# A change to a kernel

A Trainium2 kernel in Tile. Each change is traced through the code before it is run; then its result is given, and at the end why.

## The inputs

From the reference program:

~~~python
kernel_name = 'mk_conv_preact_d2_conv_nchw256_f8a961'
def setup_inputs(seed: int = 0):
    np.random.seed(seed)
    _w = jnp.asarray
    def _rec_inputs():
        import jax
        import jax.numpy as jnp
        _gk = jax.random.key(seed)
        x = -0.0002928 + 1 * jax.random.normal(jax.random.fold_in(_gk, 1), (4, 256, 64, 64), jnp.float32)
        return x
    x = _rec_inputs()
    def _L0_conv_setup():
        import jax, jax.numpy as jnp
        import numpy as np
        from jax import lax
        NUM_HEADS = 8
        HEAD_DIM = 32
        DIM = NUM_HEADS * HEAD_DIM
        SR = 2
        B, H, W = (4, 64, 64)
        key = jax.random.key(seed)
        ks = jax.random.split(key, 6)
        x = jax.random.normal(ks[0], (B, DIM, H, W), dtype=jnp.float32)
        Wq = jax.random.normal(ks[1], (DIM, DIM), dtype=jnp.float32) * (1.0 / np.sqrt(DIM))
        Wk = jax.random.normal(ks[2], (DIM, DIM, SR, SR), dtype=jnp.float32) * (1.0 / np.sqrt(DIM * SR * SR))
        Wv = jax.random.normal(ks[3], (DIM, DIM, SR, SR), dtype=jnp.float32) * (1.0 / np.sqrt(DIM * SR * SR))
        rel_h = jax.random.normal(ks[4], (1, NUM_HEADS, HEAD_DIM, 1, H // SR), dtype=jnp.float32)
        rel_w = jax.random.normal(ks[5], (1, NUM_HEADS, HEAD_DIM, W // SR, 1), dtype=jnp.float32)
        return {'x': x, 'Wq': Wq, 'Wk': Wk, 'Wv': Wv, 'rel_h': rel_h, 'rel_w': rel_w}
    _L0_conv_all = _L0_conv_setup()
    _L0_conv_in = {k: v for k, v in _L0_conv_all.items() if k in ('Wq', 'Wk', 'Wv', 'rel_h', 'rel_w', )}
    del _L0_conv_all
    def _L1_conv_setup():
        import jax, jax.numpy as jnp
        import numpy as np
        from jax import lax
        DIM = 256
        NUM_HEADS = 8
        AREA = 4
        HEAD_DIM = DIM // NUM_HEADS
        def _conv1x1(x, w, b):
            return jnp.einsum('bchw,oc->bohw', x, w) + b[None, :, None, None]
        def _dwconv7(x, w, b):
            y = lax.conv_general_dilated(x, w, window_strides=(1, 1), padding=[(3, 3), (3, 3)], dimension_numbers=('NCHW', 'OIHW', 'NCHW'), feature_group_count=x.shape[1])
            return y + b[None, :, None, None]
        key = jax.random.key(seed)
        ks = jax.random.split(key, 7)
        B, C, H, W = (4, DIM, 64, 64)
        x = jax.random.normal(ks[0], (B, C, H, W), dtype=jnp.float32)
        s = 0.02
        w_qkv = jax.random.normal(ks[1], (3 * C, C), dtype=jnp.float32) * s
        b_qkv = jnp.zeros((3 * C,), dtype=jnp.float32)
        w_pe = jax.random.normal(ks[2], (C, 1, 7, 7), dtype=jnp.float32) * s
        b_pe = jnp.zeros((C,), dtype=jnp.float32)
        w_proj = jax.random.normal(ks[3], (C, C), dtype=jnp.float32) * s
        b_proj = jnp.zeros((C,), dtype=jnp.float32)
        return {'x': x, 'w_qkv': w_qkv, 'b_qkv': b_qkv, 'w_pe': w_pe, 'b_pe': b_pe, 'w_proj': w_proj, 'b_proj': b_proj}
    _L1_conv_all = _L1_conv_setup()
    _L1_conv_in = {k: v for k, v in _L1_conv_all.items() if k in ('w_qkv', 'b_qkv', 'w_pe', 'b_pe', 'w_proj', 'b_proj', )}
    del _L1_conv_all
    return {
        "x": x,
        "L0_conv_Wq": _L0_conv_in["Wq"],
        "L0_conv_Wk": _L0_conv_in["Wk"],
        "L0_conv_Wv": _L0_conv_in["Wv"],
        "L0_conv_rel_h": _L0_conv_in["rel_h"],
        "L0_conv_rel_w": _L0_conv_in["rel_w"],
        "L1_conv_w_qkv": _L1_conv_in["w_qkv"],
        "L1_conv_b_qkv": _L1_conv_in["b_qkv"],
        "L1_conv_w_pe": _L1_conv_in["w_pe"],
        "L1_conv_b_pe": _L1_conv_in["b_pe"],
        "L1_conv_w_proj": _L1_conv_in["w_proj"],
        "L1_conv_b_proj": _L1_conv_in["b_proj"],
    }
~~~

## The kernel

This version passes the check below. Parts that the changes do not touch are left out, as marked.

~~~python
from collections import deque
from contextlib import ExitStack
import concourse.bass as bass
import concourse.tile as tile
from concourse import mybir
from concourse.masks import make_identity
from concourse._compat import with_exitstack
FP = mybir.dt.float32
I32 = mybir.dt.int32
AF = mybir.ActivationFunctionType
ALU = mybir.AluOpType
AX = mybir.AxisListType
P = 128
B, C, HH, WW = 4, 256, 64, 64
N = HH * WW
CT = C // P
NH, HD = 8, 32
NAREA = 4
TA = N // NAREA
RA = HH // NAREA
MK = 1024
NKT = MK // P
CH = 512
NCH = N // CH
RC = CH // WW
HALO = 3
RH = HH // 2
PW = WW + 2 * HALO
RP = RA + 2 * HALO
XP = WW + 8
TY, TX, NY, XT, NP, TC = 16, 2, 4, WW // 2 + 4, 88, 8
BY, BX = 2 * 16 + 5, 2 + 7
NTAP = 49
EPS = 1e-5
# ... lines 35 to 42 stand in the diff
    tc: tile.TileContext,
    x: bass.AP,
    wq0: bass.AP,
    wk0: bass.AP,
    wv0: bass.AP,
    relh: bass.AP,
    relw: bass.AP,
    wqkv: bass.AP,
    bqkv: bass.AP,
    wpe: bass.AP,
    bpe: bass.AP,
    wproj: bass.AP,
    bproj: bass.AP,
    out: bass.AP,
    bad: bass.AP,
):
    nc = tc.nc
    V, S, G, T = nc.vector, nc.scalar, nc.gpsimd, nc.tensor
    const = ctx.enter_context(tc.tile_pool(name="const", bufs=1))
    pool = ctx.enter_context(tc.tile_pool(name="work", bufs=1))
    psum = ctx.enter_context(tc.tile_pool(name="psum", bufs=1, space=bass.MemoryType.PSUM))
    dram = ctx.enter_context(tc.tile_pool(name="dram", bufs=1, space=bass.MemoryType.DRAM))
    xv = x.rearrange("b (t p) n -> b p t n", p=P)
    ov = out.rearrange("b (t p) n -> b p t n", p=P)
    xmid = [[dram.tile([P, CT, CH], FP, name=f"xmid_{b}_{c}") for c in range(NCH)] for b in range(B)]
    vala = [[dram.tile([4, HD, NH, 4 * TX, XT], FP, name=f"vala_{b}_{a}") for a in range(NAREA)] for b in range(B)]
    vals = [dram.tile([HH + 2 * HALO, TX, C, XT], FP, name=f"vals_{b}") for b in range(B)]
    conv = [dram.tile([C, HD, NY, WW // TX], FP, name=f"conv_{b}") for b in range(B)]
    bands = dram.tile([C // TC, BY, BX, TC], FP, name="bands")
    mats = [dram.tile([NP, 2, TY, TX * TC], FP, name=f"mats_{k}") for k in range(C // TC)]
    def chunk_tile(name):
        return pool.tile([P, CT, CH], FP, tag="chunk", name=name, bufs=6)
    def load_chunk(b, c, name):
# ... lines 76 to 82 stand in the diff
    wkv = const.tile([P, 2, CT, 4, C], FP, tag="wkv", name="wkv")
    wk0_sb, wv0_sb = wkv[:, 0], wkv[:, 1]
    wqkv_sb = const.tile([P, CT, 3, C], FP, name="wqkv_sb")
    wp_sb = const.tile([P, CT, C], FP, name="wp_sb")
    nc.sync.dma_start(wk0_sb, wk0.rearrange("(t p) k o -> p t k o", p=P))
    nc.sync.dma_start(wv0_sb, wv0.rearrange("(t p) k o -> p t k o", p=P))
    nc.sync.dma_start(wq0_sb, wq0.rearrange("(t p) o -> p t o", p=P))
    relh_sb = const.tile([P, CT, 32], FP, name="relh_sb")
    relw_sb = const.tile([P, CT, 32], FP, name="relw_sb")
    nc.sync.dma_start(relh_sb, relh.rearrange("(t p) j -> p t j", p=P))
    nc.sync.dma_start(relw_sb, relw.rearrange("(t p) j -> p t j", p=P))
    nc.sync.dma_start(wqkv_sb, wqkv.rearrange("(t p) k o -> p t k o", p=P))
    nc.sync.dma_start(wp_sb, wproj.rearrange("(t p) o -> p t o", p=P))
# ... lines 96 to 107 left out
    G.affine_select(
        out=gmat, in_=gmat, compare_op=ALU.is_ge, fill=0.0, base=7,
        pattern=[[8, P // 8], [0, 8]], channel_multiplier=-1,
    )
    gmat = gmat.rearrange("p g e -> p (g e)")
    neghalf = const.tile([P, CT], FP, name="neghalf")
    G.memset(neghalf, -0.5)
    ones = const.tile([P, HD], FP, name="ones")
    G.memset(ones, 1.0)
    eps = const.tile([P, 1], FP, name="eps")
    G.memset(eps, EPS)
    sums = const.tile([P, 2, len(BLOCKS) * UNITS], FP, name="sums")
    def product(out, lhsT, rhs, start, stop):
# ... lines 121 to 128 stand in the diff
        return psum.tile([P, CH], FP, tag="side", name=name, bufs=1)
    plan = {}
    def at(g, j, f):
        g, j = g + int(j // NKT), int(j % NKT)
        plan.setdefault((g, j), []).append(f)
    side = deque()
    now, last = [-1], len(BLOCKS) * UNITS * NKT
    def task(parts, f, *args):
        side.append([parts, f(*args)])
    def soon_tasks(tasks):
        for n, (parts, f, *args) in enumerate(tasks):
            side.insert(1 + n, [parts, f(*args)])
    def advance():
        side[0][0] -= 1
        next(side[0][1], None)
        if side[0][0] == 0:
            side.popleft()
    def need(made, key):
        while key not in made:
            advance()
        return made[key]
    stats, norms = {}, {}
    def stats_of(key):
        if key not in stats:
            stats[key] = pool.tile([P, CT, NCH, 6], FP, tag="st", name=f"st_{key[0]}{key[1]}", bufs=2)
        return stats[key]
    def plan_norm(key, g, j):
        name = f"{key[0]}{key[1]}"
        made = {}
        def aggregate():
            for tag, cols in (("mv", 2), ("gmean", 1), ("dev", 1), ("gvar", 1)):
                shape = [P, CT, cols] if cols > 1 else [P, CT]
                made[tag] = pool.tile(shape, FP, tag=tag, name=f"{tag}_{name}", bufs=2)
            mv = made["mv"]
            for t in range(CT):
# ... lines 164 to 177 stand in the diff
            shift, rstd = norm[:, 0, :], norm[:, 1, :]
            G.tensor_tensor(rstd, made["gvar"], neghalf, ALU.pow)
            G.tensor_tensor(shift, made["gmean"], rstd, ALU.mult)
            G.tensor_scalar(shift, shift, -1.0, None, ALU.mult)
            norms[key] = shift, rstd
        at(g, j, aggregate)
        at(g, j + 1, means)
        at(g, j + 3, variances)
    def normalize(key, dst, src, t, by_vector=False):
        shift, rstd = norms[key]
        if by_vector:
            V.tensor_scalar(dst, src, rstd[:, t : t + 1], shift[:, t : t + 1], ALU.mult, ALU.add)
            return
        S.activation(dst, src, AF.Identity, bias=shift[:, t : t + 1], scale=rstd[:, t : t + 1])
    qs, ks, vs, atts, dens, avs = {}, {}, {}, {}, {}, {}
    spare = []
    def k_tile(key):
# ... lines 195 to 230 stand in the diff
            return
        den_sb = pool.tile([P, CH], FP, tag="den", name="den_sb", bufs=1)
        few = pool.tile([P, 2, CH // HD], FP, tag="few", name="few", bufs=2)
        rows = dram.tile([4, CH], FP, tag="rows", name=f"rows_{g}", bufs=4)
        S.copy(den_sb, dens.pop(g))
        G.dma_start(rows, den_sb[0:P:HD, :])
        G.dma_start(few[:, 0, :], rows.rearrange("h (q n) -> (h q) n", n=CH // HD))
        made = {}
        def reciprocals():
            rb = made["rb"] = pool.tile([P, CH], FP, tag="rb", name="rb", bufs=1)
            recs = dram.tile([4, CH], FP, tag="recs", name=f"recs_{g}", bufs=4)
            V.reciprocal(few[:, 1, :], few[:, 0, :])
            V.tensor_reduce(sums[:, :, g], few, AX.X, ALU.add)
            G.dma_start(recs.rearrange("h (q n) -> (h q) n", n=CH // HD), few[:, 1, :])
            for h in range(4):
# ... lines 246 to 252 stand in the diff
            atts[key] = pool.tile([P, CT, CH], FP, tag="att", name="att_" + "_".join(map(str, key)), bufs=1)
        return atts[key]
    def plan_a(b, u, prep):
        key = ("A", b)
        early = prep - (5 if b else 0)
        areas = {}
        seen = {}
        def look(c):
            seen[c] = first[c] if b == 0 else load_chunk(b, c, "xs")
        def add_stats(c):
            for t in range(CT):
                V.bn_stats(out=stats_of(key)[:, t, c, :], in_=seen[c][:, t, :])
        taps = {}
        def load(a):
            areas[a] = [first[2 * a + half] if b == 0 else load_chunk(b, 2 * a + half, "xa") for half in range(2)]
        def make_taps(a, n):
# ... lines 269 to 272 left out
            normalize(
                key,
# ... lines 275 to 278 left out
            if n == 7:
                areas.pop(a)
        def make_k(a, qd):
            if "k" not in taps:
                taps["k"] = k_tile(key)
            k, ps = taps["k"], ps_side(f"k0ps_{b}_{a}_{qd}")[:, :256]
# ... lines 285 to 292 left out
            S.copy(k[:, qd, a * 256 : (a + 1) * 256], ps)
            if a == NAREA - 1:
                rows = k[:, qd, :].rearrange("p (i j) -> p i j", j=32)
                V.tensor_add(rows, rows, relh_sb[:, qd : qd + 1, :].to_broadcast([P, 32, 32]))
                V.tensor_add(rows, rows, relw_sb[:, qd, :].unsqueeze(2).to_broadcast([P, 32, 32]))
                if qd == 1:
                    ks[key] = k
        def make_v(a, m):
            if "v" not in taps:
                taps["v"] = v_tile(key)
            v, ps = taps["v"], ps_side(f"v0ps_{b}_{a}_{m}")[:, :C]
# ... lines 304 to 311 left out
            S.copy(v[:, 2 * a + m, :], ps)
            if a == NAREA - 1 and m == 1:
                vs[key] = v
        for c in range(NCH):
            at(early + c // 2, 4 * (c % 2), lambda c=c: look(c))
            at(early + c // 2, 4 * (c % 2) + 3, lambda c=c: add_stats(c))
        plan_norm(key, early + 4 if b != 1 else 0, 1)
        for a in range(NAREA):
            g = prep + (2 + 3.1 * a if b else 6 + 2.2 * a)
            at(0, int(NKT * (g - 1.6)), lambda a=a: load(a))
            for n in range(8):
                at(0, int(NKT * (g - 1.1)) + n, lambda a=a, n=n: make_taps(a, n))
            for n in range(2):
                at(0, int(NKT * (g + 0.6 * n)), lambda a=a, n=n: task(4, make_k, a, n))
                at(0, int(NKT * (g + 0.6 * n + 1.2)), lambda a=a, n=n: task(4, make_v, a, n))
# ... lines 327 to 329 left out
        def norm_chunk(c, t):
            normalize(key, hqs[c][:, t, :], hqs[c][:, t, :], t)
        def make_q(c, qd):
            if qd == 0:
                made_q[c] = pool.tile([P, 2, CH], FP, tag="q", name=f"q0_{b}_{c}", bufs=2)
            hq, ps = hqs[c], ps_side(f"q0ps_{b}_{c}_{qd}")
# ... lines 336 to 341 left out
            S.copy(made_q[c][:, qd, :], ps)
            if qd == 1:
                qs["A", b, c] = made_q.pop(c)
                hqs.pop(c)
# ... lines 346 to 349 left out
        def store_chunk(c):
            xc = xcs.pop(c)
# ... lines 352 to 354 left out
        for c in range(NCH):
# ... lines 356 to 364 left out
        return [
            (
                n % 2,
                lambda n=n: need(qs, ("A", b, n // 2))[:, n % 2, :],
                lambda: need(ks, key),
                lambda: need(vs, key),
                lambda n=n: att_of(("A", b, n // 2)),
            )
            for n in range(UNITS)
        ]
    def plan_b(b, u):
        key = ("B", b)
# ... lines 377 to 381 left out
        def norm(a, t):
            normalize(key, hs[a][:, t, :], hs[a][:, t, :], t)
        kvs, vcs = {}, {}
        def make_k(a, qd, half):
            if qd == 0 and half == 0:
                kvs["k"] = k_tile(("B", b, a))
            k, ps = kvs["k"], ps_side(f"k1ps_{b}_{a}_{qd}_{half}")
# ... lines 389 to 395 left out
            S.activation(
# ... lines 397 to 404 left out
        def make_v(a, n):
            if n == 0:
                kvs["v"] = v_tile(("B", b, a))
            v, vc = kvs["v"], vcs.pop((a, n))
            V.transpose(
                out=v[:, :, 2 * n * HD : 2 * (n + 1) * HD].rearrange("p j (h x) -> p h j x", h=2),
# ... lines 411 to 414 left out
        def make_q(c, qd):
            if qd == 0:
                kvs["q"] = pool.tile([P, 2, CH], FP, tag="q", name=f"q1_{b}_{c}", bufs=2)
            q, ps = kvs["q"], ps_side(f"q1ps_{b}_{c}_{qd}")
# ... lines 419 to 426 left out
            S.activation(q[:, qd, :], ps, AF.Identity, bias=bqkv_sb[:, 0, qd : qd + 1])
# ... lines 428 to 439 left out
        for c in range(NCH):
# ... lines 441 to 458 left out
        def add_conv(c, ts=range(CT)):
            cv, att = rest[c], atts["B", b, c]
            for t in ts:
                V.scalar_tensor_tensor(
                    by_column(cv[:, t, :]), by_column(cv[:, t, :]), bpe_sb[:, t : t + 1],
                    att[:, t, :].rearrange("p (q f) -> p q f", f=TX), ALU.add, ALU.add,
                )
        def project(c, to):
            cv, ps = rest[c], ps_side(f"ops_{b}_{c}_{to}")
            for t in range(CT):
                product(
                    ps, lhsT=wp_sb[:, t, to * P : (to + 1) * P], rhs=cv[:, t, :], start=(t == 0), stop=(t == CT - 1)
# ... lines 471 to 474 left out
            x_to = xm[:, to, :].rearrange("p (q f) -> p q f", f=TX)
            V.scalar_tensor_tensor(x_to, by_column(ps), bproj_sb[:, to : to + 1], x_to, ALU.add, ALU.add)
            if to == 1:
                rest.pop(c)
                nc.sync.dma_start(ov[b][:, :, c * CH : (c + 1) * CH], made_x.pop(c))
        def project_last(c):
            cv, xm, ps = rest[c], made_x[c], [ps_pair("ops")[:, 0, :] for _ in range(CT)]
            for t in range(CT):
                if t == CT - 1:
                    divide(len(units) - 1, units[-1])
                    add_conv(c, [t])
                    for n in range(2):
                        V.tensor_reduce(sums[:, n, len(units) - 1 :], spare[n], AX.X, ALU.add)
                for to in range(CT):
                    product(
# ... lines 490 to 496 stand in the diff
            count = ps_pair("count")[0:1, 0, 0:1]
            T.matmul(count, lhsT=least, rhs=ones[:, 0:1], start=True, stop=True)
            for to in range(CT):
                x_to = xm[:, to, :].rearrange("p (q f) -> p q f", f=TX)
                V.scalar_tensor_tensor(x_to, by_column(ps[to]), bproj_sb[:, to : to + 1], x_to, ALU.add, ALU.add)
                nc.sync.dma_start(ov[b][:, to, c * CH : (c + 1) * CH], xm[:, to, :])
                if to == 0:
                    V.tensor_scalar(bad, count, -1.0, float(P), ALU.mult, ALU.add)
        for c in range(NCH):
            g, j = u + 2 * c + 3, 5
            if b == B - 1 and c == NCH - 1:
                for t in range(CT):
                    at(g - 2, 2 + t, lambda c=c, t=t: load_rest(c, t))
# ... lines 510 to 512 left out
                continue
# ... lines 514 to 517 left out
            at(g, j + 2, lambda c=c: soon_tasks([(2, project, c, to) for to in range(CT)]))
        return [
# ... lines 520 to 526 left out
            for n in range(UNITS)
        ]
    def plan_zeros(g):
        def zeros():
            width = vals[0][0].rearrange("f c x -> (f c x)").shape[0] // P
            zero = pool.tile([P, max(3 * width, BY * BX * C // P)], FP, tag="rows", name="zero", bufs=2)
# ... lines 533 to 535 left out
            for b in range(B):
                for lo, hi in ((0, HALO), (HALO + HH, HH + 2 * HALO)):
                    nc.sync.dma_start(
                        vals[b][lo:hi].rearrange("r f c x -> (r f c x)").rearrange("(p n) -> p n", p=P),
                        zero[:, : (hi - lo) * width],
# ... lines 541 to 550 left out
        def matrices(k, dcs):
# ... lines 552 to 563 left out
            if TX + 5 in dcs:
                nc.sync.dma_start(mats[k], made.pop(k))
# ... lines 566 to 571 left out
    def plan_values(b, c, start):
# ... lines 573 to 578 left out
        def values(t):
# ... lines 580 to 583 left out
            ps = ps_side(f"vals_ps_{b}_{c}_{t}")
# ... lines 585 to 591 left out
            S.activation(
# ... lines 593 to 609 left out
        when = int(start * NKT)
# ... lines 611 to 616 left out
    shares = deque((b, k) for b in range(B) for k in range(C // TC))
    def load_share(must):
# ... lines 619 to 621 left out
        for c in range(NCH):
            if must:
                need(stored, (b, c))
            elif (b, c) not in stored:
                return
        shares.popleft()
        row, size = C * XT, TC * XT
# ... lines 629 to 633 left out
        else:
            band = pool.tile([NP, 2, TY, TX * TC], FP, tag="band", name=f"band_{b}_{k}", bufs=2)
            xs = pool.tile([NP, 2, NY, TC, XT], FP, tag="rows", name=f"rows_{b}_{k}", bufs=2)
# ... lines 637 to 647 left out
    def convolve(b, n):
        size = NY * WW // TX
        ps = ps_side(f"conv_ps_{b}_{n}")
        for k in range(2):
            band, xs = loaded.pop((b, 2 * n + k))
            for i in range(2):
                for half in range(2):
                    for m in range(4):
                        T.matmul(
                            ps[HD * m : HD * m + HD, (2 * k + i) * size : (2 * k + i + 1) * size].rearrange(
# ... lines 658 to 666 left out
        S.copy(out.rearrange("p i y -> p (i y)"), ps)
# ... lines 668 to 672 left out
    def plan_conv(b, n, start):
        when = int(start * NKT)
        room = 3 if b else 2
        for _ in range(room if n == 0 else 0):
            at(0, when - 8, lambda: len(loaded) < room and load_share(True))
        at(0, when, lambda: task(2, convolve, b, n))
    units = []
    for i, (layer, b) in enumerate(BLOCKS):
        u = i * UNITS
        if layer == "A":
            units += plan_a(b, u, u - UNITS)
            plan_norm(("B", b), u + UNITS + 1, 7)
        else:
            units += plan_b(b, u)
    plan_zeros(2)
    for b in range(B):
        for c in range(NCH):
# ... lines 690 to 698 stand in the diff
    for g, j in sorted(k for k in plan if k[0] < 0):
        do(g, j)
        while side:
            advance()
    engines = mybir.EngineType
# ... lines 704 to 753 stand in the diff
@with_exitstack
def general_path(
    ctx: ExitStack,
    tc: tile.TileContext,
    x: bass.AP,
    wq0: bass.AP,
    wk0: bass.AP,
    wv0: bass.AP,
    relh: bass.AP,
    relw: bass.AP,
    wqkv: bass.AP,
    bqkv: bass.AP,
    wpe: bass.AP,
# ... lines 767 to 770 left out
):
    nc = tc.nc
    V, S, G, T = nc.vector, nc.scalar, nc.gpsimd, nc.tensor
    const = ctx.enter_context(tc.tile_pool(name="gconst", bufs=1))
    pool = ctx.enter_context(tc.tile_pool(name="gwork", bufs=1))
    psum = ctx.enter_context(tc.tile_pool(name="gpsum", bufs=1, space=bass.MemoryType.PSUM))
    xv = x.rearrange("b (t p) n -> b p t n", p=P)
    ov = out.rearrange("b (t p) n -> b p t n", p=P)
    def load_x(b):
        tiles = []
        for a in range(NAREA):
            xt = pool.tile([P, CT, TA], FP, tag="x", name=f"x_{a}", bufs=5)
            nc.sync.dma_start(xt, xv[bass.ds(b, 1)].rearrange("o p t n -> p (o t) n")[:, :, a * TA : (a + 1) * TA])
            tiles.append(xt)
# ... lines 785 to 790 left out
    S.dma_start(wk0_sb, wk0.rearrange("(t p) k o -> p t k o", p=P))
    S.dma_start(wv0_sb, wv0.rearrange("(t p) k o -> p t k o", p=P))
    S.dma_start(wq0_sb, wq0.rearrange("(t p) o -> p t o", p=P))
    relh_sb = const.tile([P, CT, 32], FP, name="relh_sb")
    relw_sb = const.tile([P, CT, 32], FP, name="relw_sb")
    S.dma_start(relh_sb, relh.rearrange("(t p) j -> p t j", p=P))
    S.dma_start(relw_sb, relw.rearrange("(t p) j -> p t j", p=P))
# ... lines 798 to 826 left out
    def ps_small(name):
        return psum.tile([P, CH], FP, tag="m", name=name, bufs=1)
    def ps_wide(name):
        return psum.tile([P, 2, CH], FP, tag="s", name=name, bufs=3)
# ... lines 831 to 834 left out
    T.matmul(bv_ps[:, :C], lhsT=ones_row, rhs=bv_row, start=True, stop=True)
# ... lines 836 to 841 left out
    def group_stats(st, name):
# ... lines 843 to 845 left out
        mean_ps = ps_small(f"gm_{name}")
        T.matmul(mean_ps[:, :CT], lhsT=gmat, rhs=mv[:, :, 0], start=True, stop=True)
# ... lines 848 to 853 left out
        var_ps = ps_small(f"gv_{name}")
        T.matmul(var_ps[:, :CT], lhsT=gmat, rhs=dev, start=True, stop=True)
# ... lines 856 to 860 left out
    def normed(xtiles, mean, rstd, r0, r1, name):
        h = pool.tile([P, CT, RP * WW], FP, tag="h", name=f"h_{name}", bufs=2)
        for a in range(NAREA):
            lo, hi = max(r0, a * RA), min(r1, (a + 1) * RA)
            if lo < hi:
                for t in range(CT):
                    V.tensor_scalar(
                        h[:, t, (lo - r0) * WW : (hi - r0) * WW],
                        xtiles[a][:, t, (lo - a * RA) * WW : (hi - a * RA) * WW],
# ... lines 870 to 873 left out
    def pair_tiles(tag, cols, bufs, name):
        return [pool.tile([P, cols], FP, tag=tag, name=f"{name}_{s}", bufs=bufs) for s in range(2)]
    def k_tiles(name):
        tiles = pair_tiles("k", MK, 6, name)
# ... lines 878 to 881 left out
    def v_tile(name):
        v = pool.tile([P, NKT, NH // 2, 3, HD], FP, tag="v", name=name, bufs=2)
        for kt in range(NKT):
            G.memset(v[:, kt, :, 1, :], 1.0)
        return v
    def by_head_pairs(ap):
        return ap.rearrange("p (g e d) -> p g e d", e=2, d=HD)
    def spread_heads(tiles, cols, ps, bias):
        for i in range(4):
            dst = tiles[i % 2][64 * (i // 2) : 64 * (i // 2) + 32, cols]
            rows = slice(32 * i, 32 * i + 32)
            if bias is None:
                (S.copy if i < 2 else V.tensor_copy)(dst, ps[rows, :])
            elif i < 2:
                S.activation(dst, ps[rows, :], AF.Identity, bias=bias[rows, :])
            else:
                V.tensor_scalar_add(dst, ps[rows, :], bias[rows, :])
    def project_heads(tiles, cols, w, h, hcols, bias, name, wide=False):
        ps = ps_any(name, wide)
        for t in range(CT):
            T.matmul(ps, lhsT=w[:, t, :], rhs=h[:, t, hcols], start=(t == 0), stop=(t == CT - 1))
        spread_heads(tiles, cols, ps, bias)
    def max_item(u, n):
        qt, half = n // 2, n % 2
# ... lines 906 to 908 left out
        for i in range(2):
            T.matmul(
# ... lines 911 to 918 left out
        V.tensor_reduce(u.nm, u.mx, AX.X, ALU.max, negate=True)
    def max_rows(u):
        ps = ps_small("nm_rows")
        for i in range(2):
            r = 32 + 64 * i
            for qt in range(4):
                T.matmul(
# ... lines 926 to 928 left out
            S.copy(u.q[r : r + 1, :], ps[r : r + 1, :])
    def probs(u, kt):
        s = ps_wide("s_exp")
        for i in range(2):
            rows = slice(64 * i, 64 * i + 33)
            T.matmul(
                s[:, i, :], lhsT=u.k[rows, kt * P : (kt + 1) * P], rhs=u.q[rows, :],
# ... lines 936 to 938 left out
        S.activation(p, s, AF.Exp, scale=SCALE)
        return p
    def weighted(u, av, kt, p):
        for i in range(2):
            T.matmul(
                av[64 * i : 64 * i + 64, :], lhsT=u.v[:, kt, 2 * u.qd + i, u.s : u.s + 2, :],
                rhs=p[:, i, :], start=(kt == 0), stop=(kt == NKT - 1),
            )
    def divide(u, av):
        rc = pool.tile([P, CH], FP, tag="rc", name="rc", bufs=2)
        for i in range(2):
            o = slice(64 * i + 32 * u.s, 64 * i + 32 * u.s + 32)
            d = slice(64 * i + 32 - 32 * u.s, 64 * i + 64 - 32 * u.s)
            V.reciprocal(rc[o, :], av[d, :])
            row = 32 * (u.s + 2 * i)
            V.tensor_mul(u.att[row : row + 32, u.qd, :], av[o, :], rc[o, :])
    def attend(groups, side):
        units = [PairUnit(g, g % 2, s) for g in range(len(groups)) for s in range(2)]
        def open_unit(u):
            q, k, u.v_of, u.att_of = groups[u.group]()
            u.q, u.k = q[u.s], k[u.s]
        open_unit(units[0])
        for n in range(8):
            max_item(units[0], n)
        max_join(units[0])
        max_rows(units[0])
        for ui, u in enumerate(units):
            nx = units[ui + 1] if ui + 1 < len(units) else None
            u.v, u.att = u.v_of(), u.att_of()
            av = psum.tile([P, CH], FP, tag="av", name="av", bufs=1)
            todo = side.get(ui, [])
            done = 0
            before = None
            for j in range(NKT):
                p = probs(u, j)
                if nx is not None:
# ... lines 975 to 982 left out
                if before is not None:
                    weighted(u, av, j - 1, before)
                before = p
                upto = (len(todo) * (j + 1)) // NKT
                for f in todo[done:upto]:
                    f()
                done = upto
            weighted(u, av, NKT - 1, before)
            divide(u, av)
    def att_tile(name):
        return pool.tile([P, CT, CH], FP, tag="att", name=name, bufs=3)
    def layer0(b, xs):
# ... lines 995 to 1001 left out
        for a in range(NAREA):
# ... lines 1003 to 1011 left out
            for qd in range(2):
                ps = ps_any(f"k0ps_{a}_{qd}", True)[:, :256]
                for n in range(8):
                    t, u, w = n // 4, n // 2 % 2, n % 2
                    T.matmul(
# ... lines 1017 to 1022 left out
                for i in range(4):
                    rows = slice(32 * i, 32 * i + 32)
                    dst = ks[qd][i % 2][64 * (i // 2) : 64 * (i // 2) + 32, a * 256 : (a + 1) * 256]
                    V.tensor_add(
                        dst.rearrange("p (i j) -> p i j", j=32), kp[rows],
                        relw_sb[rows, qd, 8 * a : 8 * a + 8].unsqueeze(2).to_broadcast([32, 8, 32]),
                    )
            for m in range(2):
                ps = ps_any(f"v0ps_{a}_{m}", True)[:, :C]
                for n in range(8):
                    t, u, w = n // 4, n // 2 % 2, n % 2
                    T.matmul(
# ... lines 1035 to 1037 left out
                S.copy(v[:, 2 * a + m, :, 0::2, :], by_head_pairs(ps))
# ... lines 1039 to 1042 left out
        def make_q(g, wide=False):
            c, qd = g // 2, g % 2
            qs[g] = pair_tiles("q", CH, 4, f"q0_{g}")
            project_heads(
                qs[g], slice(0, CH), wq0_sb[:, :, qd * P : (qd + 1) * P], hs[c // 2],
                slice((c % 2) * CH, (c % 2 + 1) * CH), None, f"q0ps_{g}", wide,
# ... lines 1049 to 1053 left out
        def add_residual(c):
            a, half = c // 2, c % 2
            xc = xs[a][:, :, half * CH : (half + 1) * CH]
            G.tensor_tensor(xc, xc, atts[c], ALU.add)
# ... lines 1058 to 1063 left out
        side = {u: [] for u in range(2 * ngroups)}
        for a in range(1, NAREA):
            side[8 * a - 4].append(lambda a=a: make_h(a))
        for g in range(1, ngroups):
            side[2 * g - 2].append(lambda g=g: make_q(g))
        for c in range(7):
            side[4 * c + 4].append(lambda c=c: add_residual(c))
            side[4 * c + 5].append(lambda c=c: finish(c))
        make_h(0)
        make_q(0, True)
        attend(groups, side)
# ... lines 1075 to 1077 left out
    def layer1(b, xs, st):
        mean, rstd = group_stats(st, f"1")
        hs, qs, ks, vs, atts, pads, accs = {}, {}, {}, {}, {}, {}, {}
# ... lines 1081 to 1084 left out
        def own(a, c0, n):
            off = (a * RA - rows_of(a)[0]) * WW + c0
            return slice(off, off + n)
        def make_q(g, wide=False):
            a, half, qd = g // 4, g // 2 % 2, g % 2
            qs[g] = pair_tiles("q", CH, 4, f"q1_{g}")
            project_heads(
                qs[g], slice(0, CH), wqkv_sb[:, :, 0, qd * P : (qd + 1) * P], hs[a],
                own(a, half * CH, CH), bqkv_sb[:, 0, qd : qd + 1], f"q1ps_{g}", wide,
            )
        def make_k(a, qd, half, wide=False):
            if half == 0:
                ks[a, qd] = k_tiles(f"k1_{a}_{qd}")
            project_heads(
                ks[a, qd], slice(half * CH, (half + 1) * CH), wqkv_sb[:, :, 1, qd * P : (qd + 1) * P],
# ... lines 1100 to 1102 left out
        def make_v(a, m, wide=False):
# ... lines 1104 to 1106 left out
            for n in range(2):
                for t in range(CT):
                    T.matmul(
# ... lines 1110 to 1117 left out
        def make_pad(a, t):
# ... lines 1119 to 1122 left out
            for lo in range(r0, r1, 8):
                hi = min(lo + 8, r1)
                n = (hi - lo) * WW
                ps = ps_small(f"pad_ps_{a}_{t}_{lo}")
                for tt in range(CT):
                    T.matmul(
                        ps[:, :n], lhsT=wqkv_sb[:, tt, 2, t * P : (t + 1) * P],
                        rhs=hs[a][:, tt, (lo - r0) * WW : (hi - r0) * WW],
                        start=(tt == 0), stop=(tt == CT - 1),
                    )
                at = lo - (a * RA - HALO)
                S.activation(
                    pad[:, at : at + hi - lo, HALO : HALO + WW],
# ... lines 1136 to 1138 left out
        def tap(a, n):
            dy, dx = n // 7, n % 7
            if n == 0:
                for t in range(CT):
                    accs[a, t] = pool.tile([P, TA], FP, tag=f"acc{t}", name=f"acc_{a}_{t}", bufs=1)
            src = [pads[a, t][:, dy : dy + RA, dx : dx + WW] for t in range(CT)]
            acc = [accs[a, t].rearrange("p (r w) -> p r w", w=WW) for t in range(CT)]
            w = [wpe_sb[:, t, n : n + 1] for t in range(CT)]
            if n == 0:
                V.tensor_scalar(acc[0], src[0], w[0], bpe_sb[:, 0:1], ALU.mult, ALU.add)
                S.activation(acc[1], src[1], AF.Identity, bias=bpe_sb[:, 1:2], scale=w[1])
                return
            V.scalar_tensor_tensor(acc[0], src[0], w[0], acc[0], ALU.mult, ALU.add)
            tmp = pool.tile([P, TA], FP, tag="tmp", name="tmp", bufs=2)
            S.activation(tmp.rearrange("p (r w) -> p r w", w=WW), src[1], AF.Copy, scale=w[1])
            G.tensor_tensor(accs[a, 1], accs[a, 1], tmp, ALU.add)
# ... lines 1155 to 1158 left out
        def finish(a, half):
            cols = slice(half * CH, (half + 1) * CH)
            for t in range(CT):
                acc = accs[a, t][:, cols]
                G.tensor_tensor(acc, acc, atts[2 * a + half][:, t, :], ALU.add)
            o = att_tile(f"o_{a}_{half}")
            for to in range(CT):
                ps = ps_small(f"ops_{a}_{half}_{to}")
                for t in range(CT):
                    T.matmul(
                        ps, lhsT=wp_sb[:, t, to * P : (to + 1) * P], rhs=accs[a, t][:, cols],
                        start=(t == 0), stop=(t == CT - 1),
                    )
                V.scalar_tensor_tensor(
                    o[:, to, :], ps, bproj_sb[:, to : to + 1], xs[a][:, to, cols], ALU.add, ALU.add
# ... lines 1174 to 1184 left out
        side = {u: [] for u in range(2 * ngroups)}
        for a in range(NAREA):
            u0 = 8 * a
            if a > 0:
                side[u0 - 4].append(lambda a=a: make_h(a))
                for half in range(2):
                    side[u0 - 3].append(lambda a=a, half=half: make_k(a, 0, half))
                for m in range(4):
                    side[u0 - 2 + m // 2].append(lambda a=a, m=m: make_v(a, m))
                for half in range(2):
                    side[u0 - 1 + half].append(lambda a=a, half=half: finish(a - 1, half))
            for half in range(2):
                side[u0].append(lambda a=a, half=half: make_k(a, 1, half))
        for g in range(1, ngroups):
            side[2 * g - 2].append(lambda g=g: make_q(g))
        for a in range(NAREA):
            u0 = 8 * a
            for t in range(CT):
                side[u0 + 1].append(lambda a=a, t=t: make_pad(a, t))
            for n in range(49):
                side[u0 + 2 + n // 10].append(lambda a=a, n=n: tap(a, n))
        make_h(0)
        for half in range(2):
# ... lines 1208 to 1211 left out
        attend(groups, side)
        for half in range(2):
# ... lines 1214 to 1217 left out
def two_attention_layers(tc: tile.TileContext, *args: bass.AP):
    nc = tc.nc
    with tc.tile_pool(name="verdict", bufs=1) as pool:
# ... lines 1221 to 1230 left out
):
# ... lines 1232 to 1234 left out
    given = {
        "x": np.asarray(x).reshape(B, C, N),
        "wq0": np.asarray(L0_conv_Wq).T,
# ... lines 1238 to 1241 left out
        "wqkv": np.asarray(L1_conv_w_qkv).reshape(NH, 3, HD, C).transpose(3, 1, 0, 2).reshape(C, 3, C),
        "bqkv": np.asarray(L1_conv_b_qkv).reshape(NH, 3, HD).transpose(1, 0, 2).reshape(3, C),
        "wpe": np.asarray(L1_conv_w_pe).reshape(C, 49),
        "bpe": np.asarray(L1_conv_b_pe),
        "wproj": np.asarray(L1_conv_w_proj).T,
# ... lines 1247 to 1250 left out
    args = [
        nc.dram_tensor(f"in_{k}", v.shape, mybir.dt.from_np(v.dtype), kind="ExternalInput").ap()
        for k, v in given.items()
    ]
    args.append(nc.dram_tensor("out_0", (B, C, N), FP, kind="ExternalOutput").ap())
# ... lines 1256 to 1259 left out
~~~

## The check

Each version is built for the chip and then run in the instruction-level simulator with its race detector on. The run must end, and the outputs must be finite and agree with the reference within bounds. A version can fail by a data race, a semaphore race, a deadlock, NaN or inf, wrong values, a read of memory that it has not written, or a refusal by the build. The simulator fills memory that was never written with NaN and refuses most reads of bytes that still belong to an earlier tile. Tile gives a tile its slot at its first write; tiles of one tag take their slots in the order in which the code first writes them, while other ready work may be reordered; a deadlock over slots is found when the kernel is built.

## Change 1, to the kernel above

~~~diff
--- before.py
+++ after.py
@@ -35,8 +35,10 @@
 SCALE = HD ** -0.5
 MAX_STEPS = [[0, 1], [2, 3], [4], [5], [6], [7], [], []]
 LIMIT = 1e25
+PB = 6
 BLOCKS = [("A", b) for b in range(B)] + [("B", b) for b in range(B)]
 UNITS = 2 * NCH
+PHASES = -(-2 * len(BLOCKS) * UNITS * NKT // 3)
 @with_exitstack
 def direct_path(
     ctx: ExitStack,
@@ -76,7 +78,9 @@
         xc = chunk_tile(f"{name}_{b}_{c}")
         nc.sync.dma_start(xc, xv[b][:, :, c * CH : (c + 1) * CH])
         return xc
-    first = [pool.tile([P, CT, CH], FP, tag="p", name=f"first_{c}", bufs=10) for c in range(NCH)]
+    first = [pool.tile([P, CT, CH], FP, tag="p", name=f"first_{c}", bufs=PB) for c in range(PB)]
+    rest_of_first = pool.tile([P, 4, CH], FP, tag="acc", name="first", bufs=2)
+    first += [rest_of_first[:, :2, :], rest_of_first[:, 2:, :]]
     for c in range(NCH):
         nc.sync.dma_start(first[c], xv[0][:, :, c * CH : (c + 1) * CH])
     wq0_sb = const.tile([P, CT, C], FP, name="wq0_sb")
@@ -121,8 +125,12 @@
         for i in range(4):
             cols = slice(HD * i, HD * i + HD)
             T.matmul(out[cols, :], lhsT=lhsT[:, cols], rhs=rhs, start=start, stop=stop)
+    def ps_banks(n, name):
+        return psum.tile([P, 2, CH], FP, tag=f"s{n}", name=name, bufs=1)
+    turn = [0]
     def ps_pair(name):
-        return psum.tile([P, 2, CH], FP, tag="s", name=name, bufs=3)
+        turn[0] += 1
+        return ps_banks(turn[0] % 3, name)
     def ps_side(name):
         if now[0] < 0:
             return ps_pair(name)[:, 0, :]
@@ -164,14 +172,14 @@
                 V.bn_aggr(out=mv[:, t, :], in_=stats[key][:, t].rearrange("p c s -> p (c s)"))
         def means():
             mv, mean, dev = made["mv"], made["gmean"], made["dev"]
-            ps = ps_pair(f"gm_{name}")[:, 0, :CT]
+            ps = ps_side(f"gm_{name}")[:, :CT]
             T.matmul(ps, lhsT=gmat, rhs=mv[:, :, 0], start=True, stop=True)
             S.copy(mean, ps)
             V.tensor_sub(dev, mv[:, :, 0], mean)
             V.tensor_mul(dev, dev, dev)
             V.tensor_add(dev, dev, mv[:, :, 1])
         def variances():
-            ps = ps_pair(f"gv_{name}")[:, 0, :CT]
+            ps = ps_side(f"gv_{name}")[:, :CT]
             T.matmul(ps, lhsT=gmat, rhs=made["dev"], start=True, stop=True)
             S.activation(made["gvar"], ps, AF.Identity, bias=eps)
             norm = pool.tile([P, 2, CT], FP, tag="norm", name=f"norm_{name}", bufs=8)
@@ -195,36 +203,98 @@
         return pool.tile([P, 2, MK], FP, tag="k", name="k_" + "_".join(map(str, key)), bufs=2)
     def v_tile(key):
         return pool.tile([P, NKT, C], FP, tag="v", name="v_" + "_".join(map(str, key)), bufs=2)
-    def scores(unit, j):
-        q, k = unit[1](), unit[2]()
-        p = [pool.tile([P, 2, CH], FP, tag="p", name="p", bufs=10) for _ in range(2)]
-        pairs = [ps_pair("s"), ps_pair("s")]
+    HC = CH // 2
+    accs, made_p = {}, {}
+    in_bank, bank_count = tc.alloc_semaphore("in_bank"), [0]
+    def acc_of(g):
+        if g not in accs:
+            accs[g] = pool.tile([P, 4, CH], FP, tag="acc", name="acc", bufs=2)
+        return accs[g]
+    def pair_of(h):
+        return slice(2 * (h % 2), 2 * (h % 2) + 2)
+    def acc_half(g, u):
+        return acc_of(g).rearrange("p (l b) (u n) -> p u b l n", l=2, u=2)[:, u]
+    def parts_of(f):
+        full, half = (3 * f + 1) // 2, (3 * f // 2 + 1, 0) if f % 2 == 0 else (3 * f // 2, 1)
+        return (full if full < last else None), (half if half[0] < last else None)
+    def score_product(out, s, h, cols):
+        g, j = divmod(s, NKT)
+        rows, unit = slice(HD * h, HD * h + HD), units[g]
+        return T.matmul(
+            out, lhsT=unit[2]()[rows, unit[0], j * P : (j + 1) * P], rhs=unit[1]()[rows, cols], start=True, stop=True
+        )
+    def scores(f):
+        full, half = parts_of(f)
+        a, b, c = [ps_banks(n, "s") for n in ((0, 1, 2) if f % 2 == 0 else (0, 2, 1))]
+        every = slice(0, CH)
+        def half_product(h):
+            u = half[1]
+            return score_product(
+                c[:, h // 2, HC * (h % 2) : HC * (h % 2) + HC], half[0], h, slice(HC * u, HC * u + HC)
+            )
+        if half is not None:
+            for h in (1, 3):
+                first = half_product(h).then_inc(in_bank, 1)
+                tc.add_to_no_dep_group(f"first_{f}", first.ins)
+                tc.no_tile_sem_insts.add(first.ins.name)
+                bank_count[0] += 1
+        for h in (0, 2, 1, 3):
+            score_product((a, b)[h % 2][:, h // 2, :], full, h, every)
+        if half is not None:
+            fence = T.wait_ge(in_bank, bank_count[0])
+            tc.declare_fence(fence.ins, group=f"first_{f}")
+            for h in (0, 2):
+                half_product(h)
+        def exp_full(n):
+            g, j = divmod(full, NKT)
+            if j == 0:
+                p = acc_of(g)[:, pair_of(n), :]
+            else:
+                p = pool.tile([P, 2, CH], FP, tag="p", name="p", bufs=PB)
+            made_p[full, n] = p
+            S.activation(p, (a, b)[n], AF.Exp, scale=SCALE)
+        def exp_half():
+            if half is None:
+                return
+            (g, j), u = divmod(half[0], NKT), half[1]
+            if j == 0:
+                p = acc_half(g, u)
+            else:
+                p = pool.tile([P, 2, CH], FP, tag="p", name="p", bufs=PB).rearrange("p b (l n) -> p b l n", l=2)
+            made_p[half[0], 2 + u] = p
+            S.activation(p, c.rearrange("p b (l n) -> p b l n", l=2), AF.Exp, scale=SCALE)
+        return [lambda: exp_full(0), lambda: exp_full(1), exp_half]
+    def weighted(s, av, u=None):
+        g, j = divmod(s, NKT)
+        unit, v = units[g], units[g][3]()
         for h in range(4):
-            rows = slice(HD * h, HD * h + HD)
+            if u is None:
+                out, rhs = av[HD * h : HD * h + HD, :], made_p[s, h % 2][:, h // 2, :]
+            else:
+                out = av[HD * h : HD * h + HD, HC * u : HC * u + HC]
+                rhs = made_p[s, 2 + u][:, h // 2, h % 2, :]
             T.matmul(
-                pairs[h // 2][:, h % 2, :], lhsT=k[rows, unit[0], j * P : (j + 1) * P], rhs=q[rows, :],
-                start=True, stop=True,
-            )
-        exps = [lambda i=i: S.activation(p[i], pairs[i], AF.Exp, scale=SCALE) for i in range(2)]
-        return p, exps
-    def weighted(unit, j, p, av):
-        v = unit[3]()
-        for h in range(4):
-            T.matmul(
-                av[HD * h : HD * h + HD, :], lhsT=v[:, j, unit[0] * P + HD * h : unit[0] * P + HD * h + HD],
-                rhs=p[h // 2][:, h % 2, :], start=(j == 0), stop=(j == NKT - 1),
-            )
-    def divisors(g, *ps):
-        dens[g] = ps_pair("den")[:, 0, :]
-        for n, p in enumerate(ps):
+                out, lhsT=v[:, j, unit[0] * P + HD * h : unit[0] * P + HD * h + HD], rhs=rhs,
+                start=(j == 0 and not u), stop=(j == NKT - 1), skip_group_check=True,
+            )
+    def add_up(s, n):
+        g = s // NKT
+        p, acc = made_p[s, n], acc_of(g)
+        to = acc[:, pair_of(n), :] if n < 2 else acc_half(g, n - 2)
+        V.tensor_add(to, to, p)
+    def divisors(g, *extra):
+        dens[g] = ps_side("den") if g < len(units) - 1 else ps_pair("den")[:, 0, :]
+        acc = accs.pop(g)
+        sets = [lambda h: acc[:, 2 * (h % 2) + h // 2, :]] + [lambda h: made_p[s, h % 2][:, h // 2, :] for s in extra]
+        for n, p in enumerate(sets):
             for h in range(4):
                 T.matmul(
-                    dens[g][HD * h : HD * h + HD, :], lhsT=ones, rhs=p[h // 2][:, h % 2, :],
-                    start=(n == 0), stop=(n == len(ps) - 1),
+                    dens[g][HD * h : HD * h + HD, :], lhsT=ones, rhs=p(h),
+                    start=(n == 0), stop=(n == len(sets) - 1),
                 )
     def divide(g, unit):
         if g == len(units) - 1:
-            rb = pool.tile([P, CH], FP, tag="p", name="rb", bufs=10)
+            rb = pool.tile([P, CH], FP, tag="p", name="rb", bufs=PB)
             V.reciprocal(rb, dens[g])
             V.tensor_mul(unit[4]()[:, unit[0], :], avs.pop(g), rb)
             spare.extend((dens.pop(g), rb))
@@ -246,7 +316,7 @@
                 G.dma_start(rb[HD * h : HD * h + HD, :], recs[h : h + 1, :].to_broadcast([HD, CH]))
         def multiply():
             V.tensor_mul(unit[4]()[:, unit[0], :], avs.pop(g), made["rb"])
-        at(g + 1, 7 if g < len(units) - 2 else 4, reciprocals)
+        at(*((g + 2, 0) if g < len(units) - 2 else (g + 1, 6)), reciprocals)
         at(g + 2, 4 if g < len(units) - 2 else 0, multiply)
     def att_of(key):
         if key not in atts:
@@ -490,7 +560,7 @@
                         ps[to], lhsT=wp_sb[:, t, to * P : (to + 1) * P], rhs=cv[:, t, :],
                         start=(t == 0), stop=(t == CT - 1),
                     )
-            within = pool.tile([P, 2 * len(units)], FP, tag="p", name="within", bufs=10)
+            within = pool.tile([P, 2 * len(units)], FP, tag="p", name="within", bufs=PB)
             V.tensor_scalar(within, sums.rearrange("p k g -> p (k g)"), LIMIT, None, ALU.is_le)
             least = pool.tile([P, 1], FP, tag="least", name="least", bufs=1)
             V.tensor_reduce(least, within, AX.X, ALU.min)
@@ -690,9 +760,6 @@
             plan_values(b, c, (17.8, 42, 54.5, 67)[b] + (2.0, 1.5, 1.3, 2.2)[b] * c)
         for n in range(C // 16):
             plan_conv(b, n, (36, 58, 75.5, 93.5)[b] + (1.36, 1.06, 1.1, 1.1)[b] * n)
-    later = {}
-    def soon(steps, f):
-        later.setdefault(now[0] + steps, []).append(f)
     def do(g, j):
         for f in plan.pop((g, j), []):
             f()
@@ -704,50 +771,82 @@
     ctx.enter_context(
         tc.manual_schedule(engines={engines.PE, engines.Activation, engines.DVE, engines.Pool, engines.SP})
     )
-    def sum_up(g, j, ps):
-        if j == NKT - 1 and g == len(units) - 1:
-            soon(2, lambda: divisors(g, ps[0], ps[j]))
-            return
-        for i in range(2):
-            if j:
-                soon(1, lambda i=i: V.tensor_add(ps[0][i], ps[0][i], ps[j][i]))
-        if j == NKT - 1:
-            soon(3, lambda: divisors(g, ps[0]))
-            soon(3, lambda: divide(g, units[g]))
-    now[0] = 0
-    before = None
-    while now[0] < last or plan or later or side:
-        g, j = divmod(now[0], NKT)
-        if now[0] < last:
-            if j == 0:
-                ps = {}
-            ps[j], exps = scores(units[g], j)
-            exps[0]()
-        for f in later.pop(now[0], []):
-            f()
-        if before is not None:
-            weighted(*before)
-            if j == 0:
-                avs[g - 1] = pool.tile([P, CH], FP, tag="av", name="av_sb", bufs=2)
-                S.copy(avs[g - 1], before[3])
-        if now[0] < last:
-            exps[1]()
-        do(g, j)
+    final = len(units) - 1
+    av_of, weights_left, sums_left, opened = {}, {}, {}, set()
+    to_add, to_divide = deque(), deque()
+    def accumulate(s, u):
+        g = s // NKT
+        if g not in weights_left:
+            av_of[g] = psum.tile([P, CH], FP, tag="av", name="av", bufs=1)
+            weights_left[g] = 2 * NKT
+        weighted(s, av_of[g], u)
+        weights_left[g] -= 2 if u is None else 1
+        if weights_left[g] <= 2 * (NKT - 1):
+            opened.add(g)
+    def evict(g):
+        if weights_left[g] == 0 and g in av_of:
+            avs[g] = pool.tile([P, CH], FP, tag="av", name="av_sb", bufs=2)
+            S.copy(avs[g], av_of.pop(g))
+    def add_ready():
+        for _ in range(len(to_add)):
+            s, n = to_add.popleft()
+            g = s // NKT
+            if s % NKT and g not in opened:
+                to_add.append((s, n))
+                continue
+            if s % NKT and s != last - 1:
+                add_up(s, n)
+            sums_left[g] = sums_left.get(g, 2 * NKT) - 1
+            if sums_left[g] == 0:
+                to_divide.append(g)
+    def side_parts(budget):
+        mine, done = side[0] if side else None, 0
+        while done < budget and side and side[0] is mine:
+            advance()
+            done += 1
+    f = step = 0
+    before = []
+    while f < PHASES or before or plan or side or to_add or to_divide:
+        now[0] = step
+        exps = scores(f) if f < PHASES else [lambda: None] * 3
+        exps[0]()
+        due = bool(to_divide)
+        add_ready()
+        due = bool(to_divide) if f >= PHASES else due
+        cut = next((n for n in range(1, len(before)) if before[n][0] // NKT != before[0][0] // NKT), 0)
+        for s, u in before[:cut]:
+            accumulate(s, u)
+        exps[1]()
+        if cut:
+            evict(before[0][0] // NKT)
+        exps[2]()
+        while step < -(-3 * (f + 1) // 2):
+            do(*divmod(step, NKT))
+            step += 1
         waiting = sum(n for n, _ in side)
-        for n in range((waiting > 0) + (waiting > 7) + (waiting > 14) - (j == 2)):
-            if n and side[0] is not task_now:
-                break
-            task_now = side[0]
-            advance()
-            if not side:
-                break
-        before = None
-        if now[0] < last:
-            if j == 0:
-                av = psum.tile([P, CH], FP, tag="av", name="av", bufs=1)
-            sum_up(g, j, ps)
-            before = units[g], j, ps[j], av
-        now[0] += 1
+        whole = side[0][0] if side else 0
+        if due:
+            g = to_divide.popleft()
+            divisors(g, *([last - 1] if g == final else []))
+            if g < final:
+                divide(g, units[g])
+        else:
+            side_parts(2)
+        for s, u in before[cut:]:
+            accumulate(s, u)
+        add_ready()
+        if due:
+            side_parts(4)
+        elif whole > 2 or waiting > 7:
+            side_parts(2)
+        if before:
+            evict(before[-1][0] // NKT)
+        before = []
+        if f < PHASES:
+            full, half = parts_of(f)
+            before = sorted(([half] if half else []) + [(full, None)], key=lambda b: b[0])
+            to_add.extend((s, n) for s, u in before for n in ((0, 1) if u is None else (2 + u,)))
+        f += 1
 class PairUnit:
     def __init__(self, group, qd, s):
         self.group, self.qd, self.s = group, qd, s
~~~

### Trace

1. Hunks in order.
 - Constants: `PB = 6`, `PHASES`.
 - `first`: six tiles of tag "p" plus one "acc" tile cut in two.
 - PSUM: tag "s" bufs=3 becomes tags s0, s1, s2, one slot each, rotated by `turn`.
 - `plan_norm`: `means` and `variances` move to `ps_side`.
 - `scores`, `weighted`, `divisors`, new `add_up`: 1.5 key tiles per phase, semaphore `in_bank`, tag "acc".
 - `reciprocals` is scheduled later; `rb` and `within` use PB; `later`/`soon` are removed.
 - The main loop runs by phases.

2. Space. A "p" tile is 2·512·4 = 4096 B per partition. Ten become six, which frees 16384 B. "acc" is 4·512·4 = 8192 B, two slots, 16384 B. The net change is zero. PSUM holds three pairs (6 banks), side (1) and av (1): 8 of 8.

3. Phase arithmetic. There are 8 blocks, 16 units each and 8 steps per unit, so `last` = 1024 and `PHASES` = ceil(2048/3) = 683. f=0: full 0, half (1,0). f=1: full 2, half (1,1). f=10: full 15, half (16,0). f=11: full 17, half (16,1). f=681: full 1022, half (1021,1). f=682: full 1023, half (1024,0), which becomes None. Every step is covered exactly once and `full` is never None.

4. Do different row tiles meet in one bank? Full scores go to `(a, b)[h % 2][:, h // 2, :]`: four heads, four banks. Halves go to `c[:, h // 2, HC * (h % 2) ...]`, so heads 0 and 1 share a bank, as do 2 and 3. Heads 1 and 3 carry `.then_inc(in_bank, 1)` on the matmuls themselves, four full matmuls follow, then `T.wait_ge(in_bank, bank_count[0])`, then heads 0 and 2. At f=0 the wait is for 2, at f=1 for 4, at f=681 for 1364. Each wait equals every increment issued so far, and later increments sit behind it on the PE queue; no foreign increment can satisfy it. The product of head 0 has `start=True` and clears head 1's bits, but bits only, not data, and nothing accumulates there.

5. Do the readers of c see heads 1 and 3, which are in `no_tile_sem_insts`? `exp_half` also reads heads 0 and 2, which are issued after the fence; their completion therefore follows the fence and with it both first products. `declare_fence` names that group. Its inner behaviour is not printed.

6. Pair reuse. Even f: c = s2. Next phase b = s2, whose first write waits on `exp_half`, an ACT instruction with no dependency on later PE work. s1 goes the same way in the other direction. Inside the loop `ps_pair` is left only for the end.

7. av accumulation. `start=(j == 0 and not u)`. Step 16: (16,0) runs in phase 11 with start, clearing the whole bank's bits; (16,1) in phase 12 without start finds bits clear and overwrites columns 256–511. Step 17 adds after it because of the sort by step. Step 8 arrives full. For boundaries, phase 11 has `before` = (15),(16,0), cut=1: 15 is accumulated, evicted, then the new av starts. Phase 16 has (22,1),(23): no cut, and the trailing `evict` runs with weights_left 0. Slot order holds.

8. Layout. Full n puts head h at acc row 2(h%2)+h//2. The half view `(l b)` has l=h%2, b=h//2, the same row. `weighted` reads `[:, h//2, h%2, :]` for halves, and `divisors` reads `2*(h%2)+h//2`: all consistent. j=0 writes all four rows and both halves before any add.

9. Are adds into acc ahead of the j=0 weighted reads? `opened` needs weights_left ≤ 14. Step 17 in phase 12 is deferred by the first `add_ready`, then (16,1) is accumulated and the second call adds it. Step 25's half is deferred likewise within phase 17. So every "p" tile of phase f finishes use in phase f+1; three tiles per phase over two phases is six slots, and the seventh write waits only on instructions already emitted.

10. `first` holds all six "p" slots. The printed readers `add_stats` and `make_taps` for b=0 run at negative times (prep = -16, last g = -3.4), before the first exp.

11. Divisor counting. 16 entries per unit drive `sums_left` to 0. Unit 126: (1015,1) arrives at f=677, is added at 678, divided at 679, when steps below 1020 are done; `reciprocals` at (127,6) = 1022 is still ahead. Ordinary units reach `(g+2, 0)` with about four steps to spare. At f=683 step 1023 is counted and `divisors(127, 1023)` follows, with the unadded pair as the extra set. avs[127] is evicted in that same phase, after `do` handled step 1025. `project_last` therefore needs step 1026 or later; its planning line is left out.

12. Final pairs: den, two ops, count. Count returns to den's tag, whose last readers, the `spare` reductions, are emitted before it. No cycle.

13. Side bank, one slot. `den`, `means` and `variances` now share it with suspended generators. If a task has written part of its ps and then `divisors` asks for the slot, PE would wait on PE's own later work. Is a task ever left midway? A four-part task at the front is finished by `side_parts(2)` plus `whole > 2`; a two-part task finishes at once; the due path gives `side_parts(4)`. The exception is `waiting > 7` with a two-part front followed by a four-part task such as `make_k`: it stops at two, and a due phase next would deadlock. Whether the queue ever reads 2, 4, 2 or longer just before a due phase depends on part counts and times left out. New capacity is at least two parts per ordinary phase, more than the old one to two per step in small backlogs, and four-part tasks lie about five steps apart in one area. The printed lines do not establish the clash.

14. Weighing. The arithmetic, layout, bits and slots close. The riskiest new access is the shared half bank, closed by `T.wait_ge(in_bank, bank_count[0])`. The remaining danger is a slot deadlock on the side bank, possible but not shown. The forecast is a pass.

Verdict before the run: it passes the check (chance of passing: 64 in 100).

### Result

The version passed the check. It also gave the right result on a Trainium2 chip.

## Why change 1 passed

A near version failed with a data race:

~~~text
PsumBankConflict: PSUM bank conflict (core 0): PE WRITE(s_890) and the earlier PE WRITE(s_890) both use PSUM bank 2, partitions 0-31, and nothing orders them: the earlier instruction is PE instruction #531 and engine PE is only synchronized with PE instructions through #530. PSUM collision: two Tensor Engine matmuls from different row tiles (stationary operands at SBUF partitions 32 and 0, tiling mode 32x128) write the same PSUM bank quadrant (partitions 0-127 and 0-127) without ordering. The PE array runs different row tiles of one tiling mode concurrently; on trn2 this is NRT error 1004 (PSUM_COLLISION) at 4 or more fp32 columns per matmul and silently wrong sums at 1-2 columns.
[cut]
~~~

From that version to this one:

~~~diff
--- before.py
+++ after.py
@@ -206,4 +206,5 @@
     HC = CH // 2
     accs, made_p = {}, {}
+    in_bank, bank_count = tc.alloc_semaphore("in_bank"), [0]
     def acc_of(g):
         if g not in accs:
@@ -227,18 +228,22 @@
         a, b, c = [ps_banks(n, "s") for n in ((0, 1, 2) if f % 2 == 0 else (0, 2, 1))]
         every = slice(0, CH)
-        swap = 0 if half is None else 1 - half[1]
-        def half_product(h, more=0):
-            if half is None:
-                return
-            u, to = half[1], (h + swap) % 2
-            lo, hi = HC * u - (more if u else 0), HC * u + HC + (0 if u else more)
-            at_bank = HC * to - (more if u else 0)
-            score_product(c[:, h // 2, at_bank : at_bank + hi - lo], half[0], h, slice(lo, hi))
-        for h in (1, 3):
-            half_product(h, 1)
+        def half_product(h):
+            u = half[1]
+            return score_product(
+                c[:, h // 2, HC * (h % 2) : HC * (h % 2) + HC], half[0], h, slice(HC * u, HC * u + HC)
+            )
+        if half is not None:
+            for h in (1, 3):
+                first = half_product(h).then_inc(in_bank, 1)
+                tc.add_to_no_dep_group(f"first_{f}", first.ins)
+                tc.no_tile_sem_insts.add(first.ins.name)
+                bank_count[0] += 1
         for h in (0, 2, 1, 3):
             score_product((a, b)[h % 2][:, h // 2, :], full, h, every)
-        for h in (0, 2):
-            half_product(h)
+        if half is not None:
+            fence = T.wait_ge(in_bank, bank_count[0])
+            tc.declare_fence(fence.ins, group=f"first_{f}")
+            for h in (0, 2):
+                half_product(h)
         def exp_full(n):
             g, j = divmod(full, NKT)
@@ -313,5 +318,5 @@
             V.tensor_mul(unit[4]()[:, unit[0], :], avs.pop(g), made["rb"])
         at(*((g + 2, 0) if g < len(units) - 2 else (g + 1, 6)), reciprocals)
-        at(g + 2, 5 if g < len(units) - 2 else 0, multiply)
+        at(g + 2, 4 if g < len(units) - 2 else 0, multiply)
     def att_of(key):
         if key not in atts:
~~~

The weakest place is the bank that two heads share. `c[:, h // 2, HC * (h % 2) : HC * (h % 2) + HC]` puts heads 0 and 1 in one bank and heads 2 and 3 in another, each head with stationary operands at another start partition. The deciding rule is in the Trainium skill's PSUM page: different row tiles of one tiling mode writing one bank × quadrant raise a collision, and software must order them. The checker's message states the same.

The near version issued heads 1 and 3, then four full products, then heads 0 and 2, with one extra column on the first pair. Nothing in `scores` waited for the first pair before heads 0 and 2. Its message names two writes of `s_890` in bank 2, stationary partitions 32 and 0: likely heads 1 and 0 of one half step. PE was "only synchronized with PE instructions through #530", while the earlier write was #531.

Here `half_product(h).then_inc(in_bank, 1)` puts the increment on the matmul itself, which the skill calls a completion signal, and `T.wait_ge(in_bank, bank_count[0])` precedes heads 0 and 2. The count rises by 2 per phase that has a half, from 2 at f=0 to 1364 at f=681, and each wait asks for all increments issued so far. Full products need no such wait among themselves: four heads go to four banks.

The trace in hindsight. The forecast was right. Step 4 decided it: shared half bank, increments on the matmuls, exact wait values.

Step 13 is false in "more than the old one to two per step in small backlogs". Two parts per phase of 1.5 steps is about 1.33 per step, below two; the removed code gave one part for a backlog of 1 to 7, and none at j == 2, so against that backlog alone the nominal new rate is the higher and only the range "one to two" is wrong.

The result settles step 13's open doubt: no slot deadlock on the side bank arose. It also settles that `declare_fence`, left open in step 5, was accepted. Steps 11 and 13 rested partly on left-out lines: the planning of `project_last` and the task times.

To carry over. When a change packs matmuls of different row tiles of one tiling mode into one PSUM bank × quadrant, look for a wait that covers the first matmul's completion, or an explicit drain, before the second; a few matmuls between them on the PE queue did not order them here.
